# A change to a kernel

A Trainium2 kernel in raw Bass. Each change is traced through the code before it is run; then its result is given, and at the end why.

## The inputs

The reference program's inputs, by name, type and shape:

~~~text
x: float32 [2, 256, 512]
ctx_4096: float32 [2, 512, 512]
L0_xattn_x1_scale: float32 [1]
L0_xattn_x1_zp: float32 [1]
L0_xattn_x2_scale: float32 [1]
L0_xattn_x2_zp: float32 [1]
L0_ffn_c1_w: float32 [16, 512]
L0_ffn_c2_w: float32 [1792, 16]
L0_ffn_w1: float32 [1792, 512]
L0_ffn_w2t: float32 [1792, 512]
L1_xattn_Wq: float32 [512, 4096]
L1_xattn_bq: float32 [4096]
L1_xattn_Wkv: float32 [512, 2048]
L1_xattn_bkv: float32 [2048]
L1_xattn_Wo: float32 [4096, 512]
L1_xattn_bo: float32 [512]
L1_ffn_route_w: float32 [8, 512]
L1_ffn_A: float32 [8, 16, 512]
L1_ffn_Bw: float32 [8, 512, 16]
~~~

## The kernel

This version passes the check below. Parts that the changes do not touch are left out, as marked.

~~~python
from contextlib import ExitStack
import concourse.bass as bass
from concourse import mybir
ALU = mybir.AluOpType
ACT = mybir.ActivationFunctionType
AX_X = mybir.AxisListType.X
F32 = mybir.dt.float32
F32R = mybir.dt.float32r
BF16 = mybir.dt.bfloat16
P = 128
BATCH, SEQ, DIM, CTX = 2, 256, 512, 512
TOK = BATCH * SEQ
TT = TOK // P
KD = DIM // P
MT = CTX // P
INTER, BLK, RANK = 1792, 32, 16
CHUNK = 256
NCHUNK = INTER // CHUNK
CI = CHUNK // P
NHEAD, NKV, HDIM = 32, 8, 128
G = NHEAD // NKV
EXP, ER = 8, 128
EPS = 1e-5
QMAX = 255.0
CENTRE = 128.0
ROUND = 1.5 * 2.0 ** 23
# ... lines 27 to 32 stand in the diff
        def sbuf(stack, name, shape, dt):
            return stack.enter_context(nc.sbuf_tensor(name, shape, dt))
        def pair(stack, name, shape):
            return (sbuf(stack, name + "_hi", shape, F32R), sbuf(stack, name + "_lo", shape, F32R))
        def sem(name):
            return ctx.enter_context(nc.semaphore(name))
        x = sbuf(ctx, "x", [P, TT, DIM], F32)
        ctxT = pair(ctx, "ctxT", [P, KD, BATCH * CTX])
        xT = pair(ctx, "xT", [P, KD, TOK])
        bo_row = sbuf(ctx, "bo_row", [P, DIM], F32)
        ident = sbuf(ctx, "ident", [P, P], F32)
        ident_b = sbuf(ctx, "ident_b", [P, P], BF16)
        ones_b = sbuf(ctx, "ones_b", [P, P], BF16)
        bias_all = sbuf(ctx, "bias_all", [P, 48], F32)
# ... lines 47 to 55 left out
        scal = sbuf(ctx, "scal", [P, 4], F32)
        derived = sbuf(ctx, "derived", [P, 10], F32)
        row_sum = sbuf(ctx, "row_sum", [P, TT], F32)
        row_add = sbuf(ctx, "row_add", [P, TT], F32)
        neg_lo_t = sbuf(ctx, "neg_lo_t", [P, 1], F32)
        neg_lo_c = sbuf(ctx, "neg_lo_c", [P, 1], F32)
# ... lines 62 to 65 left out
        w_raw = sbuf(ctx, "w_raw", [P, RING, 512], F32)
        wk = pair(ctx, "wk", [P, KD, HDIM])
        wv = pair(ctx, "wv", [P, KD, HDIM])
        desc8 = sbuf(ctx, "desc8", [P, TT, EXP], F32)
# ... lines 70 to 75 stand in the diff
        raT = sbuf(ctx, "raT", [P, KD, ER + EXP], F32)
        bT = sbuf(ctx, "bT", [P, DIM], F32)
        whT = sbuf(ctx, "whT", [P, TOK], F32)
        wh = sbuf(ctx, "wh", [P, ER], F32)
# ... lines 80 to 88 left out
        with ExitStack() as first:
            ctx_raw = sbuf(first, "ctx_raw", [P, BATCH * MT, DIM], F32)
            ctx_q = sbuf(first, "ctx_q", [P, BATCH * MT, DIM], BF16)
            x_q = sbuf(first, "x_q", [P, TT, DIM], BF16)
            xqT = sbuf(first, "xqT", [P, KD, TOK], BF16)
            col_add = sbuf(first, "col_add", [P, BATCH, DIM], F32)
            c1_rep = sbuf(first, "c1_rep", [P, DIM], F32)
            c1T = pair(first, "c1T", [P, KD, P])
            c2_raw = sbuf(first, "c2_raw", [P, INTER // P, RANK], F32)
            c2_rep = sbuf(first, "c2_rep", [P, INTER // P, 4, 32], F32)
            bias_rows = sbuf(first, "bias_rows", [48, HDIM], F32)
            c2_stack = sbuf(first, "c2_stack", [P, INTER], F32R)
            t_stack = sbuf(first, "t_stack", [P, TOK], F32R)
            one_hot = sbuf(first, "one_hot", [P, TT, CHUNK], BF16)
            oh_eq = sbuf(first, "oh_eq", [P, 16, BLK], BF16)
            oh_key = sbuf(first, "oh_key", [P, 16, BLK], BF16)
            oh_max = sbuf(first, "oh_max", [P, 16], F32)
            oh_first = sbuf(first, "oh_first", [P, 16], F32)
            desc = sbuf(first, "desc", [P, 16, BLK], BF16)
# ... lines 108 to 116 stand in the diff
        vT = sbuf(ctx, "vT", [P, BATCH * CTX], F32)
        q = pair(ctx, "q", [P, G, TOK])
        wo = pair(ctx, "wo", [P, G, DIM])
        prob = sbuf(ctx, "prob", [P, 4, CTX], F32)
# ... lines 121 to 139 stand in the diff
        raT_made, raT_read, bT_made, bT_read = sem("raT_made"), sem("raT_read"), sem("bT_made"), sem("bT_read")
        xT3_made, xT3_read, routed, gated = sem("xT3_made"), sem("xT3_read"), sem("routed"), sem("gated")
        whT_made, whT_read, out_made, x_final = sem("whT_made"), sem("whT_read"), sem("out_made"), sem("x_final")
        w1T_made, w1T_hi, w1T_lo = sem("w1T_made"), sem("w1T_hi"), sem("w1T_lo")
        w2_hi, w2_lo = sem("w2_hi"), sem("w2_lo")
        inter_made, oh_step = sem("inter_made"), sem("oh_step")
        h_made, h_masked, hT_made, hT_hi, hT_lo = (sem(n) for n in ("h_made", "h_masked", "hT_made", "hT_hi", "hT_lo"))
        y_made = sem("y_made")
        w_hi, w_lo = sem("w_hi"), sem("w_lo")
        proj_made, proj_hi, proj_read = sem("proj_made"), sem("proj_hi"), sem("proj_read")
        bias_set, bv_set = sem("bias_set"), sem("bv_set")
        s_made, max_made, exp_made, inv_made, prob_made = (
            sem(n) for n in ("s_made", "max_made", "exp_made", "inv_made", "prob_made"))
        nb_made = sem("nb_made")
        pT_made, pT_hi, pT_lo = sem("pT_made"), sem("pT_hi"), sem("pT_lo")
        o_made, o_hi, o_lo = sem("o_made"), sem("o_hi"), sem("o_lo")
        wo_made, wo_added = sem("wo_made"), sem("wo_added")
        x_rows = x_in.rearrange("b (t p) d -> p (b t) d", p=P)
# ... lines 158 to 161 left out
        wq_cols = wq_in.rearrange("(k p) n -> k p n", p=P)
        wkv_cols = wkv_in.rearrange("(k p) n -> p k n", p=P)
        wo_rows = wo_in.rearrange("(g j p) d -> g j p d", j=G, p=P)
        def s_bank(u):
            return bank[(0, 1, 6, 7)[u % 4]][:, :]
        def o_bank(quad):
            return bank[4 + quad % 2][:, :]
        def set_bank(idx):
# ... lines 170 to 175 stand in the diff
            return nc.tensor.matmul(dst, left(1), right(0), start=False, stop=stop)
# ... lines 177 to 191 stand in the diff
            sp.dma_start(w1_raw[:, :, :], w1_rows[0]).then_inc(ld_w1, 16)
            sp.dma_start(w2_raw[:, :, :], w2_rows[0]).then_inc(ld_w2, 16)
            def weight(n, src, slot, shaped=False):
                if not isinstance(n, int) or n >= RING:
                    sp.wait_ge(w_lo, n - RING + 1)
                dst = w_raw[:, slot, :]
# ... lines 198 to 214 stand in the diff
            with sp.Fori(0, NKV - 1) as g:
                projection_weights(6 + 10 * g, 6, g + 1)
                out_weights(12 + 10 * g, 12, g)
            out_weights(6 + 10 * (NKV - 1), 6, NKV - 1)
            sp.wait_ge(proj_made, 10 * NKV)
            sp.dma_start(a_raw[:, :], a_in.rearrange("e r d -> (e r) d")).then_inc(ld_last, 16)
            sp.dma_start(r_raw[:, :], route_in).then_inc(ld_last, 16)
# ... lines 222 to 224 left out
            for t in range(TT):
                sp.wait_ge(x_final, t + 1)
                sp.dma_start(out_rows[:, t, :], x[:, t, :]).then_inc(stored, 16)
            sp.wait_ge(stored, 16 * TT)
        @block.gpsimd
        def _(pool):
# ... lines 231 to 236 left out
            nc.gpsimd.iota(desc[:, :, :], pattern=[[0, 16], [-1, BLK]], base=BLK, channel_multiplier=0,
                           allow_small_or_imprecise_dtypes=True).then_inc(pool_const, 1)
            nc.gpsimd.iota(desc8[:, :, :], pattern=[[0, TT], [-1, EXP]], base=EXP, channel_multiplier=0,
                           allow_small_or_imprecise_dtypes=True).then_inc(pool_const, 1)
            pool.wait_ge(pool_const, 3)
            nc.gpsimd.tensor_copy(ident_b[:, :], ident[:, :]).then_inc(pool_const, 1)
            def low_half(n, slot, dst_hi, dst_lo, shaped=False):
                pool.wait_ge(w_hi, n + 1)
                src = w_raw[:, slot, :]
                if shaped:
                    src = src.rearrange("p (k n) -> p k n", k=KD)
                nc.gpsimd.tensor_tensor(dst_lo, src, dst_hi, ALU.subtract).then_inc(w_lo, 1)
            def projection_low(n0, s0, i):
# ... lines 250 to 260 stand in the diff
                                        ALU.mult).then_inc(prob_made, 1)
            def group(g, last):
                at = 6 if last else 12
                for u in range(UNITS):
# ... lines 265 to 271 left out
                    if u in (9, 10, 12, 13):
                        j = (9, 10, 12, 13).index(u)
                        low_half(at + 10 * g + j, (at + j) % RING, wo[0][:, j, :], wo[1][:, j, :])
            with pool.Fori(0, NKV - 1) as g:
                group(g, False)
# ... lines 277 to 347 stand in the diff
                    if not isinstance(c, int) or c >= 1:
                        pe.wait_ge(h_masked, 4 * c - 1 + part)
                    for kk in range(2):
                        for i in range(CI):
                            ins = nc.tensor.transpose(bank[1 + part][:, kk * CHUNK + i * P:kk * CHUNK + (i + 1) * P],
# ... lines 353 to 358 stand in the diff
                    pe.wait_ge(oh_step, 10 * c - 3)
                for t in range(2 * half, 2 * half + 2):
                    ins = nc.tensor.matmul(bank[0][:, (t % 2) * CHUNK:(t % 2 + 1) * CHUNK], t_stack[:, t * P:(t + 1) * P],
                                           c2_stack[:, bass.ts(c, CHUNK)], start=True, stop=True)
                ins.then_inc(inter_made, 1)
# ... lines 364 to 376 left out
            def chunk(c, first, last):
                pe.wait_ge(w1T_lo, 2 * (c + 1))
                for t in range(TT):
                    if t >= 2:
                        pe.wait_ge(h_masked, 4 * c + t - 1)
                    for kk in range(KD):
                        ins = mm3(bank[1 + t % 2][:, 0:CHUNK], lambda s: xT[s][:, kk, t * P:(t + 1) * P],
                                  lambda s: w1T[s][:, kk, :], kk == 0, kk == KD - 1)
# ... lines 385 to 392 stand in the diff
                pe.wait_ge(w2_lo, c + 1)
                down(c, 0, first, last)
                transpose_h(c, 3)
                down(c, 1, first, last)
                down(c, 2, first, last)
# ... lines 398 to 407 stand in the diff
            chunk(NCHUNK - 1, False, True)
            def project(idx, base, g, left, right):
                if idx < 4 and g is None:
                    if idx >= 2:
                        pe.wait_ge(wo_added, 1 + idx)
                elif idx < 4:
# ... lines 414 to 438 left out
            def scores(g, u):
# ... lines 440 to 448 left out
                at = b * SEQ + lt * P
# ... lines 450 to 493 left out
            def group_rest(g, last):
# ... lines 495 to 528 left out
                    scores(g + 1, 1)
                    output(g, 2, False)
                else:
# ... lines 532 to 537 stand in the diff
            x_transposed(1, 1)
            project_vT(0, 0, None)
            x_transposed(1, 2)
            x_transposed(1, 3)
# ... lines 542 to 592 left out
        def _(act):
            def root(n):
                act.wait_ge(var_made, n + 1)
                nc.scalar.activation(ln_b[:, :], ln_a[:, :], ACT.Sqrt).then_inc(sqrt_made, 1)
            def weight_high(turn, slot, dst, shaped=False):
                act.wait_ge(ld_w[slot], 16 * turn)
                src = w_raw[:, slot, :]
                if shaped:
                    src = src.rearrange("p (k n) -> p k n", k=KD)
                nc.scalar.copy(dst, src).then_inc(w_hi, 1)
# ... lines 603 to 635 stand in the diff
                    nc.scalar.copy(w1T[0][:, 2 * part:2 * part + 2, :],
                                   bank[1 + part][:, :].rearrange("p (k n) -> p k n", k=2)).then_inc(w1T_hi, 1)
            def h_high(c, t):
                act.wait_ge(hT_made, 4 * c + t + 1)
                nc.scalar.copy(hT[0][:, :, t * P:(t + 1) * P],
                               bank[3][:, 0:CHUNK].rearrange("p (i n) -> p i n", i=CI)).then_inc(hT_hi, 1)
            def chunk(c, first, last):
# ... lines 643 to 645 left out
                nc.scalar.copy(w2[0][:, :, :], w2_raw[:, :, :]).then_inc(w2_hi, 1)
                for t in range(TT - 1):
                    h_high(c, t)
                if not last:
# ... lines 650 to 656 stand in the diff
            def k_high(s, b):
                if b == 0:
                    act.wait_ge(bias_set, 2 * s + 2)
                act.wait_ge(proj_made, 10 * s + b + 1)
                nc.scalar.activation(k[0][:, b * CTX:(b + 1) * CTX], set_bank(b), ACT.Identity,
                                     bias=bias_k[:, 0:1]).then_inc(proj_hi, 1)
            def v_high(s, b):
                act.wait_ge(proj_made, 10 * s + 5 + b)
                nc.scalar.copy(v[0][:, b * MT:(b + 1) * MT, :],
                               set_bank(4 + b).rearrange("p (m d) -> p m d", m=MT)).then_inc(proj_hi, 1)
            def q_high(s, head):
                act.wait_ge(proj_made, 10 * s + 7 + head)
                nc.scalar.activation(q[0][:, head, :], set_bank(6 + head), ACT.Identity,
                                     bias=bias_q[:, head:head + 1]).then_inc(proj_hi, 1)
# ... lines 671 to 678 left out
            def exponentials(g, u):
                act.wait_ge(max_made, UNITS * g + u + 1)
                nc.scalar.activation(prob[:, u % 4, :], s_bank(u), ACT.Exp, bias=neg_bias[:, u:u + 1],
                                     scale=SCALE, accum_out=exp_sum[:, u:u + 1]).then_inc(exp_made, 1)
# ... lines 683 to 689 left out
            def o_high(g, quad):
# ... lines 691 to 694 left out
                nc.scalar.activation(o[0][:, 2 * hp:2 * hp + 2, b * SEQ:(b + 1) * SEQ],
                                     o_bank(quad).rearrange("p (h n) -> p h n", h=2), ACT.Identity,
                                     bias=bias_v[:, 0:1]).then_inc(o_hi, 1)
            def group(g, last):
                at = 6 if last else 12
# ... lines 700 to 747 left out
        def _(dve):
            steps = [0]
            def link(ins):
                steps[0] += 1
                ins.then_inc(dve_step, 1)
                dve.wait_ge(dve_step, steps[0])
# ... lines 754 to 762 left out
            note(nc.vector.memset(neg_lo_t[64:128, :], -1.0))
            note(nc.vector.memset(neg_lo_c[32:64, :], -1.0))
            note(nc.vector.memset(neg_lo_c[96:128, :], -1.0))
            dve.wait_ge(ld_scal, 64)
            note(nc.vector.reciprocal(derived[:, 0:2], scal[:, 0:2]))
            note(nc.vector.tensor_tensor(derived[:, 2:3], scal[:, 0:1], scal[:, 1:2], ALU.mult))
# ... lines 769 to 775 stand in the diff
                note(nc.vector.bn_aggr(moments[:, t, :], stats[:, t, :]))
            def layer_norm(n):
                noted()
                nc.vector.tensor_scalar(ln_a[:, :], moments[:, :, 1], EPS, None, ALU.add).then_inc(var_made, 1)
                dve.wait_ge(sqrt_made, n + 1)
                link(nc.vector.reciprocal(ln_c[:, :], ln_b[:, :]))
# ... lines 782 to 784 left out
                link(nc.vector.tensor_tensor(rstd[:, :], ln_b[:, :], ln_c[:, :], ALU.mult))
                for t in range(TT):
                    nc.vector.tensor_scalar(xn[:, t, :], x[:, t, :], moments[:, t, 0:1], rstd[:, t:t + 1],
                                            ALU.subtract, ALU.mult).then_inc(xn_made, 1)
            def quantise(work, to, scale, zero):
# ... lines 790 to 832 stand in the diff
                noted()
                for t in range(2 * b, 2 * b + 2):
                    dve.wait_ge(ab_made, t + 1)
                    link(nc.vector.scalar_tensor_tensor(x[:, t, :], bank[4 + t][:, :], derived[:, 2:3], x[:, t, :],
# ... lines 837 to 856 stand in the diff
                    nc.vector.tensor_tensor(w1T[1][:, 2 * part:2 * part + 2, :],
                                            bank[1 + part][:, :].rearrange("p (k n) -> p k n", k=2),
                                            w1T[0][:, 2 * part:2 * part + 2, :], ALU.subtract).then_inc(w1T_lo, 1)
            def first_maxima(c, half, between=None):
                s0 = 10 * c + 5 * half
                scores = bank[0][:, :].rearrange("p (n j) -> p n j", j=BLK)
                dve.wait_ge(inter_made, 2 * c + half + 1)
                nc.vector.tensor_reduce(oh_max[:, :], scores, AX_X, ALU.max).then_inc(oh_step, 1)
                dve.wait_ge(oh_step, s0 + 1)
                nc.vector.tensor_tensor(oh_eq[:, :, :], scores, oh_max[:, :].unsqueeze(2).to_broadcast([P, 16, BLK]),
                                        ALU.is_equal).then_inc(oh_step, 1)
                dve.wait_ge(oh_step, s0 + 2)
                nc.vector.tensor_tensor(oh_key[:, :, :], oh_eq[:, :, :], desc[:, :, :], ALU.mult).then_inc(oh_step, 1)
# ... lines 870 to 888 left out
            def chunk(c, first, last):
# ... lines 890 to 901 left out
                    w1_low(c + 1)
                    first_maxima(c + 1, 0, between=lambda: h_low(c, 3))
                else:
# ... lines 905 to 911 stand in the diff
                chunk(c, False, False)
            chunk(NCHUNK - 1, False, True)
            for t in range(TT):
                dve.wait_ge(y_made, 4 * (NCHUNK - 1) + t + 1)
                nc.vector.tensor_tensor(x[:, t, :], bank[4 + t][:, :], x[:, t, :], ALU.add).then_inc(wo_added, 1)
# ... lines 917 to 919 left out
            def set_biases(s):
                nc.vector.tensor_copy(bias_q[:, :], bias_all[:, bass.ds(G * s, G)]).then_inc(bias_set, 1)
                nc.vector.tensor_copy(bias_k[:, :], bias_all[:, bass.ds(NHEAD + s, 1)]).then_inc(bias_set, 1)
# ... lines 923 to 953 left out
            def o_low(g, quad):
# ... lines 955 to 958 left out
                at = (slice(None), slice(2 * hp, 2 * hp + 2), slice(b * SEQ, (b + 1) * SEQ))
# ... lines 960 to 974 left out
            def group_rest(g, last):
# ... lines 976 to 1010 left out
                else:
                    for t in range(TT):
                        if t >= 2:
# ... lines 1014 to 1020 stand in the diff
            x_low(1, 0)
            x_low(1, 1)
            vT_copy(0, 0)
            x_low(1, 2)
            x_low(1, 3)
# ... lines 1026 to 1028 left out
            dve.wait_ge(xn_made, 3 * TT)
            dve.wait_ge(ld_bo, 16)
# ... lines 1031 to 1084 left out
    for i, (shape, dtype) in enumerate(_OUTS):
# ... lines 1086 to 1091 left out
~~~

## The check

Each version is built for the chip and then run in the instruction-level simulator with its race detector on. The run must end, and the outputs must be finite and agree with the reference within bounds. A version can fail by a data race, a semaphore race, a deadlock, NaN or inf, wrong values, a read of memory that it has not written, or a refusal by the build. The simulator fills memory that was never written with NaN and refuses most reads of bytes that still belong to an earlier tile.

## Change 1, to the kernel above

~~~diff
--- before.py
+++ after.py
@@ -27,6 +27,11 @@
 SCALE = 1.0 / HDIM ** 0.5
 RING = 5
 UNITS = 16
+SETUP = (("ctx", 0, 0), ("ctx", 0, 1), ("ctx", 0, 2), ("xq", 0), ("ctx", 0, 3), ("xq", 1), ("ctx", 1, 0), ("xq", 2),
+         ("ctx", 1, 1), ("xq", 3), ("c1",), ("col", 0), ("c2", 0), ("c2", 1), ("col", 1), ("c2", 2), ("c2", 3), ("bias",),
+         ("ctx", 1, 2), ("ctx", 1, 3))
+SETUP_BANKS = 4
+C2_PIECES = -(-INTER // 512)
 def xattn_ffn_kernel(nc: bass.Bass, x_in, ctx_in, s1_in, z1_in, s2_in, z2_in, c1_in, c2_in, w1_in, w2_in,
                      wq_in, bq_in, wkv_in, bkv_in, wo_in, bo_in, route_in, a_in, bw_in, out):
     with ExitStack() as ctx:
@@ -70,6 +75,9 @@
         with ExitStack() as early:
             wq = pair(early, "wq", [P, KD, G * HDIM])
             wq_end = nc.sbuf_base
+        with ExitStack() as early:
+            ctxT_whole = sbuf(early, "ctxT_whole", [P, KD, BATCH * CTX], F32)
+            assert nc.sbuf_base <= wq_end
         a_raw = sbuf(ctx, "a_raw", [P, DIM], F32)
         r_raw = sbuf(ctx, "r_raw", [EXP, DIM], F32)
         b_raw = sbuf(ctx, "b_raw", [P, KD, ER], F32)
@@ -108,9 +116,11 @@
             w1_raw = sbuf(first, "w1_raw", [P, CI, DIM], F32)
             w2_raw = sbuf(first, "w2_raw", [P, CI, DIM], F32)
             w1T = pair(first, "w1T", [P, KD, CHUNK])
+            h = sbuf(first, "h", [P, 2, CHUNK], F32)
+            with ExitStack() as work:
+                ctx_work = sbuf(work, "ctx_work", [P, BATCH * MT, DIM], F32)
+            hT = pair(first, "hT", [P, CI, TOK])
             w2 = pair(first, "w2", [P, CI, DIM])
-            h = sbuf(first, "h", [P, 2, CHUNK], F32)
-            hT = pair(first, "hT", [P, CI, TOK])
             xn = sbuf(first, "xn", [P, TT, DIM], F32)
         k = pair(ctx, "k", [P, BATCH * CTX])
         v = pair(ctx, "v", [P, BATCH * MT, HDIM])
@@ -121,19 +131,20 @@
         probT = [pair(ctx, f"probT{i}", [P, MT, 512]) for i in range(2)]
         o = pair(ctx, "o", [P, G, TOK])
         bank = [ctx.enter_context(nc.psum_tensor(f"bank{i}", [P, 512], F32)) for i in range(8)]
-        ld_scal, ld_x, ld_c1, ld_c2, ld_bias, ld_bo = (sem(f"ld_{n}") for n in ("scal", "x", "c1", "c2", "bias", "bo"))
+        ld_scal, ld_c1, ld_c2, ld_bias, ld_bo = (sem(f"ld_{n}") for n in ("scal", "c1", "c2", "bias", "bo"))
+        ld_x = [sem(f"ld_x{b}") for b in range(BATCH)]
         ld_ctx = [sem(f"ld_ctx{b}") for b in range(BATCH)]
         ld_w1, ld_w2, ld_last = sem("ld_w1"), sem("ld_w2"), sem("ld_last")
         ld_w = [sem(f"ld_ring{s}") for s in range(RING)]
         stored = sem("stored")
         pool_step, pool_const = sem("pool_step"), sem("pool_const")
         dve_step = sem("dve_step")
-        c1T_made, c1T_hi, c1T_lo = sem("c1T_made"), sem("c1T_hi"), sem("c1T_lo")
-        c2_spread, c2_made, c2_hi, c2_lo = sem("c2_spread"), sem("c2_made"), sem("c2_hi"), sem("c2_lo")
-        bias_made, bias_read = sem("bias_made"), sem("bias_read")
-        x_quant, ctx_quant, xq_made, xqT_read = sem("x_quant"), sem("ctx_quant"), sem("xq_made"), sem("xqT_read")
-        col_made, col_read, ab_made = sem("col_made"), sem("col_read"), sem("ab_made")
-        ctxT_made, ctxT_hi, ctxT_lo = sem("ctxT_made"), sem("ctxT_hi"), sem("ctxT_lo")
+        setup_made, setup_read = sem("setup_made"), sem("setup_read")
+        c1T_lo, c2_spread, c2_made = sem("c1T_lo"), sem("c2_spread"), sem("c2_made")
+        scales_ready, ctx_scaled, ctx_clipped, x_quant = (
+            sem(n) for n in ("scales_ready", "ctx_scaled", "ctx_clipped", "x_quant"))
+        ctx_quant = [sem(f"ctx_quant{b}") for b in range(BATCH)]
+        row_summed, ab_made, ctxT_lo = sem("row_summed"), sem("ab_made"), sem("ctxT_lo")
         var_made, sqrt_made, xn_made = sem("var_made"), sem("sqrt_made"), sem("xn_made")
         xT_made, xT_hi, xT_lo = sem("xT_made"), sem("xT_hi"), sem("xT_lo")
         t_made, t_hi, t_lo = sem("t_made"), sem("t_hi"), sem("t_lo")
@@ -170,6 +181,15 @@
             return bank[(0, 1, 6, 7, 2, 3, 6, 7, 6, 7)[idx]][:, :]
         def out_bank(t, last):
             return bank[((0, 1, 6, 7) if last else (6, 7, 5, 5))[t]][:, :]
+        def setup_count(*job):
+            return SETUP.index(job) + 1
+        def x_bank(n, kk):
+            return bank[((0, 3), (2, 3))[n][kk % 2]][:, :]
+        def flat(tile):
+            return tile[:, :, :].rearrange("p a b -> p (a b)")
+        def c2_piece(i):
+            at, n = 512 * i, min(512, INTER - 512 * i)
+            return c2_stack[:, at:at + n], ctx_work[:, i, 0:n]
         def mm3(dst, left, right, start, stop, sl=None, sr=None):
             nc.tensor.matmul(dst, left(0), right(0), start=start, stop=False)
             nc.tensor.matmul(dst, left(0), right(1), start=False, stop=False)
@@ -177,15 +197,14 @@
         block = ctx.enter_context(nc.Block())
         @block.sync
         def _(sp):
-            for i, src in enumerate((s1_in, s2_in, z1_in, z2_in)):
-                sp.dma_start(scal[:, i:i + 1], src.rearrange("(a n) -> a n", a=1).to_broadcast([P, 1])).then_inc(ld_scal, 16)
-            sp.dma_start(x[:, :, :], x_rows).then_inc(ld_x, 16)
+            for b in range(BATCH):
+                sp.dma_start(x[:, 2 * b:2 * b + 2, :], x_rows[:, 2 * b:2 * b + 2, :]).then_inc(ld_x[b], 16)
             for b in range(BATCH):
                 sp.dma_start(ctx_raw[:, b * MT:(b + 1) * MT, :], ctx_rows[b]).then_inc(ld_ctx[b], 16)
-            sp.dma_start(c2_raw[:, :, :], c2_in.rearrange("(i p) r -> p i r", p=P)).then_inc(ld_c2, 16)
             sp.wait_ge(pool_const, 1)
             for r in range(4):
                 sp.dma_start(c1_rep[32 * r:32 * r + RANK, :], c1_in).then_inc(ld_c1, 16)
+            sp.dma_start(c2_raw[:, :, :], c2_in.rearrange("(i p) r -> p i r", p=P)).then_inc(ld_c2, 16)
             sp.dma_start(bias_rows[0:32, :], bq_in.rearrange("(h d) -> h d", d=HDIM)).then_inc(ld_bias, 16)
             sp.dma_start(bias_rows[32:48, :], bkv_in.rearrange("(h d) -> h d", d=HDIM)).then_inc(ld_bias, 16)
             sp.dma_start(bo_row[:, :], bo_in.rearrange("(a n) -> a n", a=1).to_broadcast([P, DIM])).then_inc(ld_bo, 16)
@@ -198,17 +217,24 @@
                 if shaped:
                     dst = dst.rearrange("p (k n) -> p k n", k=KD)
                 sp.dma_start(dst, src).then_inc(ld_w[slot], 16)
-            def projection_weights(n0, s0, g):
-                weight(n0, wkv_cols[:, :, bass.ts(g, HDIM)], s0 % RING, True)
-                weight(n0 + 1, wkv_cols[:, :, bass.ds(g * HDIM + NKV * HDIM, HDIM)], (s0 + 1) % RING, True)
-                for kk in range(KD):
-                    weight(n0 + 2 + kk, wq_cols[kk, :, bass.ts(g, G * HDIM)], (s0 + 2 + kk) % RING)
-            projection_weights(0, 0, 0)
-            with sp.Fori(1, NCHUNK) as c:
+            def projection_weights(n0, s0, g, parts=range(2 + KD)):
+                for i in parts:
+                    if i == 0:
+                        weight(n0, wkv_cols[:, :, bass.ts(g, HDIM)], s0 % RING, True)
+                    elif i == 1:
+                        weight(n0 + 1, wkv_cols[:, :, bass.ds(g * HDIM + NKV * HDIM, HDIM)], (s0 + 1) % RING, True)
+                    else:
+                        weight(n0 + i, wq_cols[i - 2, :, bass.ts(g, G * HDIM)], (s0 + i) % RING)
+            def chunk_weights(c):
                 sp.wait_ge(w1T_made, 2 * c)
                 sp.dma_start(w1_raw[:, :, :], w1_rows[c]).then_inc(ld_w1, 16)
                 sp.wait_ge(w2_lo, c)
                 sp.dma_start(w2_raw[:, :, :], w2_rows[c]).then_inc(ld_w2, 16)
+            projection_weights(0, 0, 0, range(RING))
+            chunk_weights(1)
+            projection_weights(0, 0, 0, range(RING, 2 + KD))
+            with sp.Fori(2, NCHUNK) as c:
+                chunk_weights(c)
             def out_weights(n0, s0, g):
                 for j in range(G):
                     weight(n0 + j, wo_rows[g, j], (s0 + j) % RING)
@@ -250,11 +276,38 @@
                 hi, lo = ((w[:, :, :] for w in wk) if i == 0 else (w[:, :, :] for w in wv) if i == 1 else
                           (w[:, i - 2, :] for w in wq))
                 low_half(n0 + i, (s0 + i) % RING, hi, lo, i < 2)
+            pool.wait_ge(scales_ready, 1)
+            for b in range(BATCH):
+                pool.wait_ge(ld_ctx[b], 16)
+                for i in range(MT):
+                    nc.gpsimd.tensor_scalar(ctx_work[:, b * MT + i, :], ctx_raw[:, b * MT + i, :], derived[:, 1:2], scal[:, 3:4],
+                                            ALU.mult, ALU.add).then_inc(ctx_scaled, 1)
+            pool.wait_ge(ctx_clipped, MT)
+            for i in range(MT):
+                nc.gpsimd.tensor_scalar(ctx_work[:, i, :], ctx_work[:, i, :], 1.0, ROUND, ALU.mult, ALU.add).then_inc(pool_step, 1)
+            for i in range(MT):
+                pool.wait_ge(pool_step, 2 + i)
+                nc.gpsimd.tensor_scalar(ctx_q[:, i, :], ctx_work[:, i, :], 1.0, -(ROUND + CENTRE), ALU.mult,
+                                        ALU.add).then_inc(ctx_quant[0], 1)
+            for job in SETUP:
+                if job[0] == "c1":
+                    pool.wait_ge(setup_read, setup_count(*job))
+                    nc.gpsimd.tensor_tensor(flat(c1T[1]), flat(h), flat(c1T[0]),
+                                            ALU.subtract).then_inc(c1T_lo, 1)
+            for job in SETUP:
+                if job[0] == "ctx":
+                    pool.wait_ge(setup_read, setup_count(*job))
+                    at = (slice(None), job[2], slice(job[1] * CTX, (job[1] + 1) * CTX))
+                    nc.gpsimd.tensor_tensor(ctxT[1][at], ctxT_whole[at], ctxT[0][at],
+                                            ALU.subtract).then_inc(ctxT_lo, 1)
+            def w2_low(c):
+                pool.wait_ge(w2_hi, c + 1)
+                nc.gpsimd.tensor_tensor(w2[1][:, :, :], w2_raw[:, :, :], w2[0][:, :, :], ALU.subtract).then_inc(w2_lo, 1)
+            w2_low(0)
             for i in range(6):
                 projection_low(0, 0, i)
-            with pool.Fori(0, NCHUNK) as c:
-                pool.wait_ge(w2_hi, c + 1)
-                nc.gpsimd.tensor_tensor(w2[1][:, :, :], w2_raw[:, :, :], w2[0][:, :, :], ALU.subtract).then_inc(w2_lo, 1)
+            with pool.Fori(1, NCHUNK) as c:
+                w2_low(c)
             def normalise(g, u):
                 pool.wait_ge(inv_made, UNITS * g + u + 1)
                 nc.gpsimd.tensor_tensor(prob[:, u % 4, :], prob[:, u % 4, :], exp_inv[:, u:u + 1].to_broadcast([P, CTX]),
@@ -277,71 +330,64 @@
             group(NKV - 1, True)
         @block.tensor
         def _(pe):
-            pe.wait_ge(pool_const, 6)
-            pe.wait_ge(ld_c1, 64)
-            for kk in range(KD):
-                ins = nc.tensor.transpose(bank[2][:, kk * P:(kk + 1) * P], c1_rep[:, kk * P:(kk + 1) * P], ident[:, :])
-            ins.then_inc(c1T_made, 1)
-            pe.wait_ge(c2_spread, 4)
-            for b4 in range(4):
-                for i in range(4 * b4, min(4 * b4 + 4, INTER // P)):
-                    ins = nc.tensor.transpose(bank[3 + b4][:, (i % 4) * P:(i % 4 + 1) * P],
-                                              c2_rep[:, i, :, :].rearrange("p a b -> p (a b)"), ident[:, :])
-                ins.then_inc(c2_made, 1)
-            pe.wait_ge(ld_bias, 32)
-            nc.tensor.transpose(bank[7][:, 0:48], bias_rows[:, :], ident[0:48, 0:48]).then_inc(bias_made, 1)
-            for t in range(TT):
-                pe.wait_ge(x_quant, t + 1)
-                if t >= 2:
-                    pe.wait_ge(xqT_read, t - 1)
-                for kk in range(KD):
-                    ins = nc.tensor.transpose(bank[t % 2][:, :].bitcast(BF16)[:, kk * P:(kk + 1) * P],
-                                              x_q[:, t, kk * P:(kk + 1) * P], ident_b[:, :])
-                ins.then_inc(xq_made, 1)
-            pe.wait_ge(xqT_read, TT)
-            pe.wait_ge(c1T_lo, 1)
-            pe.wait_ge(c2_lo, 1)
-            for b in range(BATCH):
-                pe.wait_ge(ctx_quant, b + 1)
-                for kk in range(MT):
-                    ins = nc.tensor.matmul(bank[2 + b][:, :], ones_b[:, :], ctx_q[:, b * MT + kk, :],
-                                           start=(kk == 0), stop=(kk == MT - 1))
-                ins.then_inc(col_made, 1)
-                if b == 0:
-                    pe.wait_ge(bias_read, 1)
-                    pe.wait_ge(c2_lo, 4)
+            def setup_job(n, job):
+                if n >= SETUP_BANKS:
+                    pe.wait_ge(setup_read, n - SETUP_BANKS + 1)
+                to, kind = bank[n % SETUP_BANKS][:, :], job[0]
+                if kind == "ctx":
+                    b, kk = job[1:]
+                    pe.wait_ge(ld_ctx[b], 16)
+                    for m in range(MT):
+                        ins = nc.tensor.transpose(to[:, m * P:(m + 1) * P], ctx_raw[:, b * MT + m, kk * P:(kk + 1) * P],
+                                                  ident[:, :])
+                elif kind == "xq":
+                    pe.wait_ge(x_quant, job[1] + 1)
+                    for kk in range(KD):
+                        ins = nc.tensor.transpose(to.bitcast(BF16)[:, kk * P:(kk + 1) * P],
+                                                  x_q[:, job[1], kk * P:(kk + 1) * P], ident_b[:, :])
+                elif kind == "c1":
+                    pe.wait_ge(ld_c1, 64)
+                    for kk in range(KD):
+                        ins = nc.tensor.transpose(to[:, kk * P:(kk + 1) * P], c1_rep[:, kk * P:(kk + 1) * P], ident[:, :])
+                elif kind == "c2":
+                    pe.wait_ge(c2_spread, 4)
+                    for i in range(4 * job[1], min(4 * job[1] + 4, INTER // P)):
+                        ins = nc.tensor.transpose(to[:, (i % 4) * P:(i % 4 + 1) * P],
+                                                  c2_rep[:, i, :, :].rearrange("p a b -> p (a b)"), ident[:, :])
+                elif kind == "bias":
+                    pe.wait_ge(ld_bias, 32)
+                    ins = nc.tensor.transpose(to[:, 0:48], bias_rows[:, :], ident[0:48, 0:48])
+                else:
+                    b = job[1]
+                    pe.wait_ge(ctx_quant[b], MT)
+                    for kk in range(MT):
+                        ins = nc.tensor.matmul(to, ones_b[:, :], ctx_q[:, b * MT + kk, :],
+                                               start=(kk == 0), stop=(kk == MT - 1))
+                ins.then_inc(setup_made, 1)
+            def quantised_product(b):
+                pe.wait_ge(setup_read, setup_count("xq", TT - 1))
+                pe.wait_ge(ctx_quant[b], MT)
                 for t in range(2 * b, 2 * b + 2):
                     for kk in range(MT):
                         ins = nc.tensor.matmul(bank[4 + t][:, :], xqT[:, kk, t * P:(t + 1) * P],
                                                ctx_q[:, b * MT + kk, :], start=(kk == 0), stop=(kk == MT - 1))
                     ins.then_inc(ab_made, 1)
-            for b in range(BATCH):
-                pe.wait_ge(ld_ctx[b], 16)
-                for kk in range(KD):
-                    n = b * KD + kk
-                    if n >= 2:
-                        pe.wait_ge(ctxT_lo, n - 1)
-                    for m in range(MT):
-                        ins = nc.tensor.transpose(bank[n % 2][:, m * P:(m + 1) * P],
-                                                  ctx_raw[:, b * MT + m, kk * P:(kk + 1) * P], ident[:, :])
-                    ins.then_inc(ctxT_made, 1)
+            pe.wait_ge(pool_const, 6)
+            for n, job in enumerate(SETUP):
+                setup_job(n, job)
+                if job == ("c2", 1):
+                    quantised_product(0)
+                elif job == ("col", 1):
+                    quantised_product(1)
             def x_transposed(n, kk):
                 if kk >= 2:
                     pe.wait_ge(xT_lo, KD * n + kk - 1)
                 for t in range(TT):
                     if kk == 0:
                         pe.wait_ge(xn_made, TT * (n + 1) + t + 1)
-                    ins = nc.tensor.transpose(bank[2 * n + kk % 2][:, t * P:(t + 1) * P], xn[:, t, kk * P:(kk + 1) * P],
+                    ins = nc.tensor.transpose(x_bank(n, kk)[:, t * P:(t + 1) * P], xn[:, t, kk * P:(kk + 1) * P],
                                               ident[:, :])
                 ins.then_inc(xT_made, 1)
-            pe.wait_ge(ctxT_lo, 2 * KD)
-            for kk in range(KD):
-                x_transposed(0, kk)
-            pe.wait_ge(xT_lo, KD)
-            pe.wait_ge(col_read, 1)
-            for kk in range(KD):
-                ins = mm3(bank[2][:, :], lambda s: c1T[s][:, kk, :], lambda s: xT[s][:, kk, :], kk == 0, kk == KD - 1)
-            ins.then_inc(t_made, 1)
             def transpose_w1(c):
                 pe.wait_ge(ld_w1, 16 * (c + 1))
                 for part in range(2):
@@ -353,6 +399,9 @@
                                                       w1_raw[:, i, (2 * part + kk) * P:(2 * part + kk + 1) * P], ident[:, :])
                     ins.then_inc(w1T_made, 1)
             def inter(c, half):
+                if half == 0 and isinstance(c, int) and c == 0:
+                    pe.wait_ge(t_lo, 1)
+                    pe.wait_ge(c2_made, C2_PIECES)
                 if half == 1:
                     pe.wait_ge(oh_step, 10 * c + 2)
                 elif not isinstance(c, int) or c >= 1:
@@ -385,8 +434,8 @@
                     ins.then_inc(h_made, 1)
                     if t >= 1:
                         transpose_h(c, t - 1)
-                    if first and t == 1:
-                        inter(0, 1)
+                    if first and t < 2:
+                        inter(0, t)
                 if not last:
                     transpose_w1(c + 1)
                     inter(c + 1, 0)
@@ -398,10 +447,15 @@
                 if not last:
                     inter(c + 1, 1)
                 down(c, 3, first, last)
-            pe.wait_ge(t_lo, 1)
-            pe.wait_ge(col_read, 2)
+            pe.wait_ge(setup_read, len(SETUP))
             transpose_w1(0)
-            inter(0, 0)
+            for kk in range(KD):
+                x_transposed(0, kk)
+            pe.wait_ge(xT_lo, KD)
+            pe.wait_ge(c1T_lo, 1)
+            for kk in range(KD):
+                ins = mm3(bank[0][:, :], lambda s: c1T[s][:, kk, :], lambda s: xT[s][:, kk, :], kk == 0, kk == KD - 1)
+            ins.then_inc(t_made, 1)
             chunk(0, True, False)
             with pe.Fori(1, NCHUNK - 1) as c:
                 chunk(c, False, False)
@@ -532,6 +586,7 @@
                     output(g, 2, True)
                     output(g, 3, True)
             weights_ready(2)
+            pe.wait_ge(ctxT_lo, 2 * KD)
             project_k(0, 0, None)
             project_k(1, 0, None)
             x_transposed(1, 0)
@@ -603,33 +658,46 @@
             def projection_high(turns, s0, i):
                 dst = wk[0][:, :, :] if i == 0 else wv[0][:, :, :] if i == 1 else wq[0][:, i - 2, :]
                 weight_high(turns + (s0 + i) // RING + 1, (s0 + i) % RING, dst, i < 2)
+            for i, src in enumerate((s1_in, s2_in, z1_in, z2_in)):
+                act.dma_start(scal[:, i:i + 1], src.rearrange("(a n) -> a n", a=1).to_broadcast([P, 1])).then_inc(ld_scal, 16)
             root(0)
-            act.wait_ge(c1T_made, 1)
-            nc.scalar.copy(c1T[0][:, :, :].rearrange("p k n -> p (k n)"), bank[2][:, :]).then_inc(c1T_hi, 1)
-            for b4 in range(4):
-                at, n = 512 * b4, min(512, INTER - 512 * b4)
-                act.wait_ge(c2_made, b4 + 1)
-                nc.scalar.copy(c2_stack[:, at:at + n], bank[3 + b4][:, 0:n]).then_inc(c2_hi, 1)
-            act.wait_ge(bias_made, 1)
-            nc.scalar.copy(bias_all[:, :], bank[7][:, 0:48]).then_inc(bias_read, 1)
-            for t in range(TT):
-                act.wait_ge(xq_made, t + 1)
-                nc.scalar.copy(xqT[:, :, t * P:(t + 1) * P],
-                               bank[t % 2][:, 0:256].bitcast(BF16).rearrange("p (k n) -> p k n", k=KD)).then_inc(xqT_read, 1)
-            for i in range(6):
-                projection_high(0, 0, i)
-            root(1)
-            for n in range(2 * KD):
-                act.wait_ge(ctxT_made, n + 1)
-                b, kk = n // KD, n % KD
-                nc.scalar.copy(ctxT[0][:, kk, b * CTX:(b + 1) * CTX], bank[n % 2][:, :]).then_inc(ctxT_hi, 1)
+            for n, job in enumerate(SETUP):
+                kind, src = job[0], bank[n % SETUP_BANKS][:, :]
+                if kind == "c1":
+                    act.wait_ge(pool_const, 2)
+                    act.wait_ge(ld_c2, 16)
+                    for r in range(4):
+                        nc.scalar.copy(c2_rep[:, :, r, 0:RANK], c2_raw[:, :, :]).then_inc(c2_spread, 1)
+                    for t in range(TT):
+                        if t >= 1:
+                            act.wait_ge(row_summed, t)
+                        nc.scalar.activation(flat(h), x_q[:, t, :], ACT.Identity,
+                                             accum_out=row_sum[:, t:t + 1]).then_inc(row_summed, 1)
+                act.wait_ge(setup_made, n + 1)
+                if kind == "ctx":
+                    at = (slice(None), job[2], slice(job[1] * CTX, (job[1] + 1) * CTX))
+                    nc.scalar.copy(ctxT[0][at], src)
+                    nc.scalar.copy(ctxT_whole[at], src).then_inc(setup_read, 1)
+                elif kind == "xq":
+                    t = job[1]
+                    nc.scalar.copy(xqT[:, :, t * P:(t + 1) * P],
+                                   src[:, 0:256].bitcast(BF16).rearrange("p (k n) -> p k n", k=KD)).then_inc(setup_read, 1)
+                elif kind == "c1":
+                    nc.scalar.copy(flat(c1T[0]), src)
+                    act.wait_ge(row_summed, TT)
+                    nc.scalar.copy(flat(h), src).then_inc(setup_read, 1)
+                elif kind == "c2":
+                    hi, whole = c2_piece(job[1])
+                    nc.scalar.copy(hi, src[:, 0:whole.shape[1]])
+                    nc.scalar.copy(whole, src[:, 0:whole.shape[1]]).then_inc(setup_read, 1)
+                elif kind == "bias":
+                    nc.scalar.copy(bias_all[:, :], src[:, 0:48]).then_inc(setup_read, 1)
+                else:
+                    nc.scalar.activation(col_add[:, job[1], :], src, ACT.Identity, scale=derived[:, 5:6]).then_inc(setup_read, 1)
             def x_high(n):
                 for kk in range(KD):
                     act.wait_ge(xT_made, KD * n + kk + 1)
-                    nc.scalar.copy(xT[0][:, kk, :], bank[2 * n + kk % 2][:, :]).then_inc(xT_hi, 1)
-            x_high(0)
-            act.wait_ge(t_made, 1)
-            nc.scalar.copy(t_stack[:, :], bank[2][:, :]).then_inc(t_hi, 1)
+                    nc.scalar.copy(xT[0][:, kk, :], x_bank(n, kk)).then_inc(xT_hi, 1)
             def w1_high(c):
                 for part in range(2):
                     act.wait_ge(w1T_made, 2 * c + part + 1)
@@ -650,7 +718,13 @@
                     w1_high(c + 1)
                 h_high(c, TT - 1)
             w1_high(0)
+            root(1)
+            x_high(0)
+            act.wait_ge(t_made, 1)
+            nc.scalar.copy(t_stack[:, :], bank[0][:, :]).then_inc(t_hi, 1)
             chunk(0, True, False)
+            for i in range(6):
+                projection_high(0, 0, i)
             with act.Fori(1, NCHUNK - 1) as c:
                 chunk(c, False, False)
             chunk(NCHUNK - 1, False, True)
@@ -769,7 +843,8 @@
             note(nc.vector.tensor_scalar(derived[:, 3:5], scal[:, 2:4], CENTRE, None, ALU.subtract))
             noted()
             link(nc.vector.tensor_scalar(derived[:, 5:7], derived[:, 3:5], derived[:, 2:3], -1.0, ALU.mult, ALU.mult))
-            link(nc.vector.tensor_scalar(derived[:, 7:8], derived[:, 5:6], derived[:, 4:5], -float(CTX), ALU.mult, ALU.mult))
+            nc.vector.tensor_scalar(derived[:, 7:8], derived[:, 5:6], derived[:, 4:5], -float(CTX), ALU.mult, ALU.mult)\
+                .then_inc(scales_ready, 1)
             def tile_moments(t):
                 note(nc.vector.bn_stats(stats[:, t, :], x[:, t, :]))
                 noted()
@@ -790,43 +865,31 @@
                 link(nc.vector.tensor_scalar(work, work, scale, zero, ALU.mult, ALU.add))
                 link(nc.vector.tensor_scalar(work, work, 0.0, QMAX, ALU.max, ALU.min))
                 return nc.vector.tensor_scalar(to, work, ROUND, ROUND + CENTRE, ALU.add, ALU.subtract)
-            dve.wait_ge(pool_const, 2)
-            dve.wait_ge(ld_c2, 16)
-            for r in range(4):
-                nc.vector.tensor_copy(c2_rep[:, :, r, 0:RANK], c2_raw[:, :, :]).then_inc(c2_spread, 1)
-            dve.wait_ge(ld_x, 16)
             for t in range(TT):
+                if t % 2 == 0:
+                    dve.wait_ge(ld_x[t // 2], 16)
                 tile_moments(t)
             layer_norm(0)
-            dve.wait_ge(xn_made, TT)
             for t in range(TT):
+                dve.wait_ge(xn_made, t + 1)
                 quantise(xn[:, t, :], x_q[:, t, :], derived[:, 0:1], scal[:, 2:3]).then_inc(x_quant, 1)
-            for b in range(BATCH):
-                dve.wait_ge(ld_ctx[b], 16)
-                part = slice(b * MT, (b + 1) * MT)
-                if b == 0:
-                    dve.wait_ge(x_quant, TT)
-                else:
-                    dve.wait_ge(ctx_quant, b)
-                link(nc.vector.tensor_scalar(xn[:, :, :], ctx_raw[:, part, :], derived[:, 1:2], scal[:, 3:4], ALU.mult, ALU.add))
-                link(nc.vector.tensor_scalar(xn[:, :, :], xn[:, :, :], 0.0, QMAX, ALU.max, ALU.min))
-                nc.vector.tensor_scalar(ctx_q[:, part, :], xn[:, :, :], ROUND, ROUND + CENTRE, ALU.add,
-                                        ALU.subtract).then_inc(ctx_quant, 1)
-            dve.wait_ge(c1T_hi, 1)
-            nc.vector.tensor_tensor(c1T[1][:, :, :].rearrange("p k n -> p (k n)"), bank[2][:, :],
-                                    c1T[0][:, :, :].rearrange("p k n -> p (k n)"), ALU.subtract).then_inc(c1T_lo, 1)
-            for b4 in range(4):
-                at, n = 512 * b4, min(512, INTER - 512 * b4)
-                dve.wait_ge(c2_hi, b4 + 1)
-                nc.vector.scalar_tensor_tensor(c2_stack[:, at:at + n], c2_stack[:, at:at + n], neg_lo_c[:, 0:1],
-                                               bank[3 + b4][:, 0:n], ALU.mult, ALU.add).then_inc(c2_lo, 1)
-            link(nc.vector.tensor_reduce(row_sum[:, :], x_q[:, :, :], AX_X, ALU.add))
+                if t == 1:
+                    dve.wait_ge(ctx_scaled, MT)
+                    for i in range(MT):
+                        nc.vector.tensor_scalar(ctx_work[:, i, :], ctx_work[:, i, :], 0.0, QMAX, ALU.max, ALU.min)\
+                            .then_inc(ctx_clipped, 1)
+            dve.wait_ge(ctx_scaled, 2 * MT)
+            for i in range(MT):
+                nc.vector.tensor_scalar(ctx_work[:, MT + i, :], ctx_work[:, MT + i, :], 0.0, QMAX, ALU.max, ALU.min).then_inc(ctx_clipped, 1)
+            for i in range(MT):
+                dve.wait_ge(ctx_clipped, MT + i + 1)
+                nc.vector.tensor_scalar(ctx_q[:, MT + i, :], ctx_work[:, MT + i, :], ROUND, ROUND + CENTRE, ALU.add,
+                                        ALU.subtract).then_inc(ctx_quant[1], 1)
+            dve.wait_ge(scales_ready, 1)
+            dve.wait_ge(row_summed, TT)
             link(nc.vector.tensor_scalar(row_add[:, :], row_sum[:, :], derived[:, 6:7], derived[:, 7:8], ALU.mult, ALU.add))
             for b in range(BATCH):
-                dve.wait_ge(col_made, b + 1)
-                nc.vector.tensor_scalar(col_add[:, b, :], bank[2 + b][:, :], derived[:, 5:6], None, ALU.mult)\
-                    .then_inc(col_read, 1)
-                dve.wait_ge(col_read, b + 1)
+                dve.wait_ge(setup_read, setup_count("col", b))
                 for t in range(2 * b, 2 * b + 2):
                     note(nc.vector.scalar_tensor_tensor(x[:, t, :], x[:, t, :], row_add[:, t:t + 1], col_add[:, b, :],
                                                         ALU.add, ALU.add))
@@ -837,20 +900,15 @@
                                                         ALU.mult, ALU.add))
                     tile_moments(t)
             layer_norm(1)
-            for n in range(2 * KD):
-                b, kk = n // KD, n % KD
-                dve.wait_ge(ctxT_hi, n + 1)
-                nc.vector.tensor_tensor(ctxT[1][:, kk, b * CTX:(b + 1) * CTX], bank[n % 2][:, :],
-                                        ctxT[0][:, kk, b * CTX:(b + 1) * CTX], ALU.subtract).then_inc(ctxT_lo, 1)
             def x_low(n, kk):
                 dve.wait_ge(xT_hi, KD * n + kk + 1)
-                nc.vector.tensor_tensor(xT[1][:, kk, :], bank[2 * n + kk % 2][:, :], xT[0][:, kk, :], ALU.subtract)\
+                nc.vector.tensor_tensor(xT[1][:, kk, :], x_bank(n, kk), xT[0][:, kk, :], ALU.subtract)\
                     .then_inc(xT_lo, 1)
-            for kk in range(KD):
-                x_low(0, kk)
-            dve.wait_ge(t_hi, 1)
-            nc.vector.scalar_tensor_tensor(t_stack[:, :], t_stack[:, :], neg_lo_t[:, 0:1], bank[2][:, :],
-                                           ALU.mult, ALU.add).then_inc(t_lo, 1)
+            def c2_together(i):
+                dve.wait_ge(setup_read, setup_count("c2", i))
+                hi, whole = c2_piece(i)
+                nc.vector.scalar_tensor_tensor(hi, hi, neg_lo_c[:, 0:1], whole, ALU.mult,
+                                               ALU.add).then_inc(c2_made, 1)
             def w1_low(c):
                 for part in range(2):
                     dve.wait_ge(w1T_hi, 2 * c + part + 1)
@@ -905,7 +963,15 @@
                     h_low(c, 3)
                 if not last:
                     first_maxima(c + 1, 1)
+            c2_together(0)
+            for kk in range(KD):
+                x_low(0, kk)
             w1_low(0)
+            for i in range(1, C2_PIECES):
+                c2_together(i)
+            dve.wait_ge(t_hi, 1)
+            nc.vector.scalar_tensor_tensor(t_stack[:, :], t_stack[:, :], neg_lo_t[:, 0:1], bank[0][:, :],
+                                           ALU.mult, ALU.add).then_inc(t_lo, 1)
             first_maxima(0, 0)
             chunk(0, True, False)
             with dve.Fori(1, NCHUNK - 1) as c:
@@ -1014,7 +1080,7 @@
                             add_output(g, t, True)
                         dve.wait_ge(wo_added, 4 * (g + 1) + t + 1)
                         tile_moments(t)
-            dve.wait_ge(bias_read, 1)
+            dve.wait_ge(setup_read, setup_count("bias"))
             set_biases(0)
             k_low(0, 0)
             k_low(0, 1)
~~~

### Trace

1. Hunks in order.
- Constants: `SETUP` (20 jobs), `SETUP_BANKS`, `C2_PIECES`.
- SBUF: `ctxT_whole` laid over `wq`; `ctx_work` laid over what follows `h`, namely `hT` then `w2`.
- Semaphores: `ld_x` split in two; `setup_made`/`setup_read` replace many; `ctx_quant` split; `row_summed`, `ctx_scaled`, `ctx_clipped`, `scales_ready` added.
- Helpers: `setup_count`, `x_bank`, `flat`, `c2_piece`.
- SP: `scal` loads leave, x in halves, ring weight 5 behind `chunk_weights(1)`.
- Pool: context quantisation, low halves of c1T and ctxT, `w2_low(0)` first.
- PE: job list on banks 0–3, `inter(0, 0)` inside chunk 0, t product in bank 0.
- ACT: `scal` DMAs, evacuation, row sums, later projections.
- DVE: smaller setup, `c2_together`.

2. Space. `ctxT_whole` takes 4*1024*4 = 16 KiB; `wq` is 2 * 4*512*4 = 16 KiB, so the new assert holds. `ctx_work` is 8*512*4 = 16 KiB; `hT` is 2 * 4 KiB and `w2` 2 * 4 KiB. Thus rows 0–3 of `ctx_work` are `hT`, rows 4–7 are `w2`, and `h` and `xn` lie outside. There is no growth.

3. Scalars. ACT issues four DMAs on `ld_scal`; DVE waits for the full 64 before any reciprocal. ACT then enters `root(0)`, which needs only DVE's `var_made`, so no cycle. Pool waits `scales_ready` 1, raised after the linked derived steps, so `derived[:, 1:2]` and `scal[:, 3:4]` are ready.

4. Context quantisation. Pool raises `ctx_scaled` to 8. DVE waits 4 after quantising t=1 and clips rows 0–3; Pool waits `ctx_clipped` 4, and DVE's first four increments are exactly those rows. Pool adds ROUND, raising `pool_step`, then waits `2 + i` for row i. That needs a starting count of 1; the earlier `pool_step` lines (231–236) are left out. The constant 2 fits one earlier step, but this is not settled by the printed lines. Arithmetic: 12582912 + 128 is exact in fp32, so the two-step form rounds as the old one did. Batch 1 on DVE waits `ctx_scaled` 8, then `ctx_clipped` 5..8 before each final step: each row is complete.

5. PSUM ring. Job n uses bank n % 4 and from n=4 waits `setup_read` n-3. Job 4 waits 1, job 11 waits 8, job 19 waits 16. Each ACT job raises `setup_read` once, on its last read. For ctx and c2 the first copy has no increment; the Trainium skill's PSUM page says the ScalarE queue is strict FIFO, so the second copy's increment is behind it. Pool never names a bank, only `ctxT_whole` and `h`, which respects the rule that GpSimd cannot reach PSUM.

6. Do the jobs deadlock? xq 0–3 need `x_quant` from DVE, whose pause at t=1 needs Pool's first four scalings; those need DMA and `scales_ready` only. col 0 (n=11) needs `ctx_quant[0]` 4, from Pool. Before c1 (n=10) ACT spreads `c2_raw` to `c2_spread` 4, ahead of PE's c2 wait. `quantised_product(0)` waits `setup_read` 10, covering xq 3. col 1 needs DVE's batch 1, which DVE finishes before it waits on `row_summed` or any setup job. The list drains to 20.

7. Row sums through `h`. At c1 ACT has waited `setup_made` 10 for xq 3, hence `x_quant` 4, so all of `x_q` is written. Each activation waits the previous `row_summed`, and the copy of c1 into `flat(h)` waits TT. Pool reads `h` after `setup_read` 11. Who overwrites `h` next? Chunk 0, after `h_made`; PE passes `c1T_lo` 1 before the t product, so Pool's read is over.

8. c2 and rows 0–3 of `ctx_work`. ACT writes `whole` for piece i only after PE's c2 job, which follows col 0 and so `ctx_quant[0]` 4: Pool's last read is done. Pieces are 512, 512, 512, 256 wide. DVE reads them and raises `c2_made` to 4. `hT` is first written after `transpose_h(0, 0)`, which PE issues at t=1, behind `inter(0, 0)` with `pe.wait_ge(c2_made, C2_PIECES)` at t=0. The overlay holds. Rows 4–7: ACT's write of `w2[0]` follows its col 1 job, so DVE's batch 1 reads are done, and Pool's `w2[1]` follows `w2_hi`.

9. `ctxT_whole` against `wq`. ACT writes `wq[0]` in `projection_high` after chunk 0. Could Pool still be subtracting? ACT's last step there, `h_high(c, TT - 1)`, waits `hT_made` 4; PE makes that in `transpose_h(c, 3)`, after `pe.wait_ge(w2_lo, c + 1)`; Pool's `w2_low(0)` stands behind all eight ctxT subtractions in its queue. That chain orders them. Of the other tenants of this region visible here, `a_raw` and `r_raw` load after `proj_made` 10*NKV. Lines 80 to 88 are not shown.

10. Between setup and chunk 0. PE waits `setup_read` 20, transposes w1 into banks 1 and 2, then x into banks 0 and 3. ACT does `w1_high(0)`, `root(1)`, `x_high(0)`. DVE reaches `c2_together(0)` and `x_low` after `layer_norm(1)`, which needs `root(1)`; ACT gets there since `w1_high(0)` needs only PE. PE's x transposes for kk=2, 3 wait `xT_lo` 1, 2, so banks 0 and 3 are free. The t product overwrites bank 0 after `xT_lo` 4.
DVE's `w1_low(0)` comes before its `t_hi` wait and needs only `w1T_hi`.

11. Chunk 0. PE runs t=0 into bank 1 after `w1T_lo` 2, then `inter(0, 0)` after `t_lo` 1, so DVE's read of bank 0 is over. DVE's `first_maxima(0, 0)` waits `inter_made` 1, now given. At t=1 `inter(0, 1)` stands where it stood, waiting `oh_step` 2. DVE chunk lines are partly left out, but its position relative to these is unchanged. A middle chunk takes the `elif` unchanged.

12. Weights. SP fills ring slots 0–4, then `chunk_weights(1)` waits `w1T_made` 2 and `w2_lo` 1; Pool gives the latter before any projection, and ACT raises `w2_hi` in chunk 0. Weight 5 waits `w_lo` 1, which needs `w_hi` 1 from ACT after chunk 0; chunk 0 needs w1 for chunk 1, already issued. ACT's projection 5 then receives its load, and `chunk_weights(2)` follows. No circle forms.

13. `xn` rewritten by `layer_norm(1)`: the old `x_quant` wait is gone, but DVE has waited `setup_read` for col 0, which lies behind xq 3. `bias_all` is covered by `setup_count("bias")` = 18, and `ctxT_lo` 8 stands before `project_k`.

14. No fault has been followed to a failure. The riskiest access is ACT's write of `wq` over `ctxT_whole`, closed by `pe.wait_ge(w2_lo, c + 1)`. The base count of `pool_step` and the detector's treatment of unsignalled ACT copies are the remaining doubts; a data race would be the likeliest alternative. The forecast is a pass.

Verdict before the run: it passes the check (chance of passing: 80 in 100).

### Result

The version passed the check.

## Why change 1 passed

A near version deadlocked:

~~~text
DeadlockException: Deadlock detected!
simulate(): machine quiescent with 32 timeline(s) still parked — deadlock:
  core 0 I-2057: parked on SemWait { wait: SyncWait { sync_type: semaphore, id: 156, ant_name: Some("w1T_made"), wait_mode: sem_ge_imm, wait_value: Some(3), wait_reg: None }, receive_overhead_ns: 8 }
  core 0 I-264: parked on SemWait { wait: SyncWait { sync_type: semaphore, id: 169, ant_name: Some("w_hi"), wait_mode: sem_ge_imm, wait_value: Some(1), wait_reg: None }, receive_overhead_ns: 35 }
[cut]
~~~

From that version to this one:

~~~diff
--- before.py
+++ after.py
@@ -218,15 +218,22 @@
                     dst = dst.rearrange("p (k n) -> p k n", k=KD)
                 sp.dma_start(dst, src).then_inc(ld_w[slot], 16)
-            def projection_weights(n0, s0, g):
-                weight(n0, wkv_cols[:, :, bass.ts(g, HDIM)], s0 % RING, True)
-                weight(n0 + 1, wkv_cols[:, :, bass.ds(g * HDIM + NKV * HDIM, HDIM)], (s0 + 1) % RING, True)
-                for kk in range(KD):
-                    weight(n0 + 2 + kk, wq_cols[kk, :, bass.ts(g, G * HDIM)], (s0 + 2 + kk) % RING)
-            projection_weights(0, 0, 0)
-            with sp.Fori(1, NCHUNK) as c:
+            def projection_weights(n0, s0, g, parts=range(2 + KD)):
+                for i in parts:
+                    if i == 0:
+                        weight(n0, wkv_cols[:, :, bass.ts(g, HDIM)], s0 % RING, True)
+                    elif i == 1:
+                        weight(n0 + 1, wkv_cols[:, :, bass.ds(g * HDIM + NKV * HDIM, HDIM)], (s0 + 1) % RING, True)
+                    else:
+                        weight(n0 + i, wq_cols[i - 2, :, bass.ts(g, G * HDIM)], (s0 + i) % RING)
+            def chunk_weights(c):
                 sp.wait_ge(w1T_made, 2 * c)
                 sp.dma_start(w1_raw[:, :, :], w1_rows[c]).then_inc(ld_w1, 16)
                 sp.wait_ge(w2_lo, c)
                 sp.dma_start(w2_raw[:, :, :], w2_rows[c]).then_inc(ld_w2, 16)
+            projection_weights(0, 0, 0, range(RING))
+            chunk_weights(1)
+            projection_weights(0, 0, 0, range(RING, 2 + KD))
+            with sp.Fori(2, NCHUNK) as c:
+                chunk_weights(c)
             def out_weights(n0, s0, g):
                 for j in range(G):
~~~

The place most likely to break is SP's in-order queue. ACT now issues `projection_high(0, 0, i)` only after `chunk(0, True, False)`, so the first `w_hi` comes after chunk 0, and Pool's `low_half` gives the first `w_lo` after that. The ring has `RING = 5` slots, while a projection has six weights, so weight 5 must pass `sp.wait_ge(w_lo, n - RING + 1)`, that is `w_lo` 1.

In the near version `projection_weights(0, 0, 0)` put all six before the chunk loop. SP then stood at `w_lo` 1, before weight 5, with chunk 1's `w1_raw` load behind it. Chunk 0 itself needs that load: with `not last`, PE runs `transpose_w1(c + 1)` and ACT `w1_high(c + 1)` inside it. The message fits: one instruction parked on `w1T_made` 3, likely ACT's `w1_high(1)`, and one on `w_hi` 1, likely Pool's `low_half`. That closes the circle SP, PE, ACT, Pool, SP.

Here `projection_weights(0, 0, 0, range(RING))` issues five weights, and `chunk_weights(1)` comes before the sixth. Its wait on `w1T_made` 2 is met by `transpose_w1(0)`, which PE issues before chunk 0; its wait on `w2_lo` 1 is met during chunk 0, because ACT raises `w2_hi` there and `w2_low(0)` stands before Pool's projections. The rule is in-order waiting on one queue, read from the code; the message shows the stop.

The trace in hindsight. The forecast was right. Step 12 decided it: it found weight 5 waiting for `w_lo` 1, saw that chunk 0 needs w1 for chunk 1 "already issued", and found the circle broken by `chunk_weights(1)` and `w2_low(0)`. The two waits printed in the near version's message fit that circle, and the lines that differ remove it.



Step 4 left the starting count of `pool_step` to lines not shown; the result settles that the run ends and the values agree. Step 11 relied on DVE chunk lines partly left out, and step 9 left other users of the region open; the pass covers both in the simulator only. The doubt in step 14 about ACT copies without an increment is also settled for the race detector. On a chip these points are not run.

To carry over. When one engine's work is moved after a loop's first trip, check every in-order queue that feeds both: a load that this trip needs must not stand behind a ring-slot wait that only the moved work can meet.
